# A change to a kernel

A Trainium2 kernel in Tile. Each change is traced through the code before it is run; then its result is given, and at the end why.

## The inputs

The reference program's inputs, by name, type and shape:

~~~text
L0_attn_a_x: float32 [4, 512, 128]
L0_attn_a_W: float32 [400, 128]
L0_attn_b_Wi: float32 [128, 128]
L0_attn_b_Wf: float32 [128, 128]
L0_attn_b_Wg: float32 [128, 128]
L0_attn_b_conv_i: float32 [128, 4]
L0_attn_b_conv_f: float32 [128, 4]
L0_attn_b_g_norm_weight: float32 [128]
L0_attn_b_Wo: float32 [128, 128]
L0_ffn_gate_w: float32 [8, 128]
L0_ffn_expert_bias: float32 [8]
L0_ffn_w1: float32 [8, 128, 352]
L0_ffn_w2: float32 [8, 352, 128]
L0_ffn_w3: float32 [8, 128, 352]
~~~

## The kernel

This version passes the check below.

~~~python
from contextlib import ExitStack
import concourse.bass as bass
import concourse.tile as tile
from concourse import mybir
from concourse.masks import make_identity
from concourse._compat import with_exitstack
FP = mybir.dt.float32
BF = mybir.dt.bfloat16
I32 = mybir.dt.int32
AF = mybir.ActivationFunctionType
ALU = mybir.AluOpType
AX = mybir.AxisListType
PSUM = bass.MemoryType.PSUM
P = 128
LN_EPS = 1e-5
ATT_EPS = 1e-7
RMS_EPS = 1e-5
NEG = -1.0e30
LOW = -3.0e38
ET = mybir.EngineType
@with_exitstack
def kernel_body(
    ctx: ExitStack,
    tc: tile.TileContext,
    x: bass.AP,
    W: bass.AP,
    Wi: bass.AP,
    Wf: bass.AP,
    Wg: bass.AP,
    conv_i: bass.AP,
    conv_f: bass.AP,
    g_norm: bass.AP,
    Wo: bass.AP,
    gate_w: bass.AP,
    expert_bias: bass.AP,
    w1: bass.AP,
    w2: bass.AP,
    w3: bass.AP,
    out: bass.AP,
):
    nc = tc.nc
    B, T, C = x.shape
    NB = T // P
    NH = W.shape[0] - 3 * C
    HS = C // NH
    HV = HS + 1
    NG = NH // 4
    NE, _, HID = w1.shape
    CK = conv_i.shape[1]
    FCH = [(f, min(P, HID - f)) for f in range(0, HID, P)]
    f0l = FCH[-1][0]
    HT = B // 2 * NB
    NS = (2 * HT * P + NE * (P - 1)) // P
    assert T == 4 * P and C == P and HS == 8
    const = ctx.enter_context(tc.tile_pool(name="const", bufs=1))
    resid = ctx.enter_context(tc.tile_pool(name="resid", bufs=B))
    lnp = ctx.enter_context(tc.tile_pool(name="ln", bufs=1))
    rp = ctx.enter_context(tc.tile_pool(name="route", bufs=1))
    ps_r = ctx.enter_context(tc.tile_pool(name="ps_r", bufs=3, space=PSUM))
    ps_1 = ctx.enter_context(tc.tile_pool(name="ps_1", bufs=1, space=PSUM))
    wnat = const.tile([P, 4, C], FP, tag="wnat", name="wnat")
    xs = []
    for b in range(B):
        xb = resid.tile([P, NB, C], FP, tag="x", name=f"x0_{b}")
        nc.sync.dma_start(out=xb, in_=x[b].rearrange("(n p) c -> p n c", p=P))
        xs.append(xb)
        if b == 0:
            nc.sync.dma_start(
                out=wnat[:, 0:3, :], in_=W[0 : 3 * C, :].rearrange("(k p) c -> p k c", p=P)
            )
            nc.sync.dma_start(out=wnat[:NH, 3, :], in_=W[3 * C : 3 * C + NH, :])
    gnat = const.tile([NE, C], FP, tag="gnat", name="gnat")
    bias8 = const.tile([P, NE], FP, tag="bias8", name="bias8")
    w13 = const.tile([P, NE, 2, HID], FP, tag="w13", name="w13")
    w2s = const.tile([P, NE, len(FCH), C], FP, tag="w2s", name="w2s")
    hw = const.tile([P, 4, C], FP, tag="hw", name="hw")
    cw = const.tile([P, 2, CK], FP, tag="cw", name="cw")
    gn = const.tile([P, 1], FP, tag="gn", name="gn")
    zero = const.tile([P, C], FP, tag="zero", name="zero")
    xg = [tc.dram_tile([NS * P, C], FP, name=f"xg_{q}") for q in range(2)]
    yg = [tc.dram_tile([NS * P, C], FP, name=f"yg_{q}") for q in range(2)]
    def later_loads():
        nc.sync.dma_start(out=gnat, in_=gate_w)
        nc.sync.dma_start(out=bias8, in_=expert_bias.partition_broadcast(P))
        nc.sync.dma_start(out=cw[:, 0, :], in_=conv_i)
        nc.sync.dma_start(out=cw[:, 1, :], in_=conv_f)
        nc.sync.dma_start(out=gn, in_=g_norm.unsqueeze(1))
        for k, w in enumerate((Wi, Wf, Wg, Wo)):
            nc.sync.dma_start(out=hw[:, k, :], in_=w)
        nc.sync.dma_start(out=w13[:, :, 0, :], in_=w1.rearrange("e c f -> c e f"))
        nc.sync.dma_start(out=w13[:, :, 1, :], in_=w3.rearrange("e c f -> c e f"))
        for k, (f0, fn) in enumerate(FCH):
            nc.sync.dma_start(
                out=w2s[:fn, :, k, :], in_=w2[:, f0 : f0 + fn, :].rearrange("e f c -> f e c")
            )
    def clear(q):
        nc.sync.dma_start(
            out=xg[q].rearrange("(n p) c -> p n c", p=P),
            in_=zero.unsqueeze(1).to_broadcast([P, NS, C]),
        )
    ident = const.tile([P, P], FP, tag="ident", name="ident")
    make_identity(nc, ident)
    ones = const.tile([P, P], FP, tag="ones", name="ones")
    nc.gpsimd.memset(ones, 1.0)
    upto = const.tile([P, P], FP, tag="upto", name="upto")
    nc.gpsimd.affine_select(
        out=upto, in_=ones, pattern=[[1, P]], compare_op=ALU.is_ge, fill=0.0,
        base=0, channel_multiplier=-1,
    )
    after = const.tile([P, P], FP, tag="after", name="after")
    nc.gpsimd.affine_select(
        out=after, in_=ones, pattern=[[-1, P]], compare_op=ALU.is_gt, fill=0.0,
        base=0, channel_multiplier=1,
    )
    negm = const.tile([P, P], FP, tag="negm", name="negm")
    nc.vector.tensor_scalar(negm, upto, -NEG, NEG, ALU.mult, ALU.add)
    negm4 = const.tile([P, 4, P], BF, tag="negm4", name="negm4")
    nc.vector.tensor_copy(negm4, negm.unsqueeze(1).to_broadcast([P, 4, P]))
    identb = const.tile([P, P], BF, tag="identb", name="identb")
    nc.vector.tensor_copy(identb, ident)
    mhalf = const.tile([P, 1], FP, tag="mhalf", name="mhalf")
    nc.vector.memset(mhalf, -0.5)
    aeps = const.tile([P, 1], FP, tag="aeps", name="aeps")
    nc.vector.memset(aeps, ATT_EPS)
    upto_b = const.tile([P, P], BF, tag="upto_b", name="upto_b")
    nc.vector.tensor_tensor(upto_b, upto, ident, ALU.subtract)
    ones_b = const.tile([P, P], BF, tag="ones_b", name="ones_b")
    nc.gpsimd.memset(ones_b, 1.0)
    kidx = const.tile([P, HT], FP, tag="kidx", name="kidx")
    jidx = const.tile([P, NS], FP, tag="jidx", name="jidx")
    nc.gpsimd.iota(
        kidx, pattern=[[P, HT]], base=0, channel_multiplier=0,
        allow_small_or_imprecise_dtypes=True,
    )
    nc.gpsimd.iota(
        jidx, pattern=[[1, NS]], base=0, channel_multiplier=0,
        allow_small_or_imprecise_dtypes=True,
    )
    nc.gpsimd.memset(w2s[HID - f0l :, :, len(FCH) - 1, :], 0.0)
    nc.gpsimd.memset(zero, 0.0)
    eidx = const.tile([P, NE], FP, tag="eidx", name="eidx")
    for e in range(NE):
        nc.gpsimd.memset(eidx[:, e : e + 1], float(e - NE))
    END = object()
    def ring(nm):
        return ps_r.tile([P, 2, T], FP, tag="r", name=nm)
    def run(stream):
        for _ in stream:
            pass
    def chain(*streams):
        for s in streams:
            yield from s
    def both(*streams):
        streams = list(streams)
        while streams:
            streams = [s for s in streams if next(s, END) is not END]
            yield
    def skip(n):
        for _ in range(n):
            yield
    def normed(xb, dst, nm):
        st = lnp.tile([P, NB, nc.vector.BN_STATS_DIM], FP, tag="st", name=f"st_{nm}", bufs=2)
        mv = lnp.tile([P, NB, nc.vector.BN_AGGR_DIM], FP, tag="mv", name=f"mv_{nm}", bufs=2)
        for n in range(NB):
            nc.vector.bn_stats(st[:, n, :], xb[:, n, :])
        for n in range(NB):
            nc.vector.bn_aggr(mv[:, n, :], st[:, n, :])
        rs = lnp.tile([P, NB], FP, tag="rs", name=f"rs_{nm}", bufs=2)
        nc.gpsimd.tensor_scalar(rs, mv[:, :, 1], LN_EPS, None, ALU.add)
        nc.gpsimd.tensor_tensor(rs, rs, mhalf[:, 0:1].to_broadcast([P, NB]), ALU.pow)
        for n in range(NB):
            nc.vector.tensor_scalar(
                dst[:, n, :], xb[:, n, :], mv[:, n, 0:1], rs[:, n : n + 1],
                ALU.subtract, ALU.mult,
            )
    def turned(dst, xn, nm):
        ps = ring(f"ps_{nm}")[:, 0, :]
        for n in range(NB):
            nc.tensor.transpose(ps[:, n * P : (n + 1) * P], xn[:, n, :], ident)
        nc.scalar.copy(dst, ps)
    gT = const.tile([P, NE], FP, tag="gT", name="gT")
    hsel = const.tile([P, NG], FP, tag="hsel", name="hsel")
    wT = const.tile([P, 4, P], FP, tag="wT", name="wT")
    wfk = const.tile([P, CK, C], FP, tag="wfk", name="wfk")
    def weights():
        pw = ring("pw")
        p4 = pw[:, 0, :].rearrange("p (k c) -> p k c", k=4)
        for k in range(3):
            nc.tensor.transpose(p4[:, k, :], wnat[:, k, :], ident)
        nc.tensor.transpose(p4[:, 3, :NH], wnat[:NH, 3, :], ident[:NH, :NH])
        nc.scalar.copy(wT[:, 0:3, :], p4[:, 0:3, :])
        nc.scalar.copy(wT[:, 3, :NH], p4[:, 3, :NH])
        nc.vector.tensor_reduce(
            hsel, ident.rearrange("p (j g d) -> p g j d", g=NG, d=HS), AX.XY, ALU.add
        )
    def later_weights():
        pw = ring("pw2")
        nc.tensor.transpose(pw[:, 0, 0:NE], gnat, ident[:NE, :NE])
        nc.vector.tensor_copy(gT, pw[:, 0, 0:NE])
        dg = rp.tile([P, CK, C], FP, tag="xn", name="dg")
        nc.gpsimd.tensor_tensor(
            dg, ident.unsqueeze(1).to_broadcast([P, CK, C]),
            cw[:, 1, :].unsqueeze(2).to_broadcast([P, CK, C]), ALU.mult,
        )
        yield
        pc = ring("pc")[:, 0, :]
        nc.tensor.matmul(pc, ones, dg, start=True, stop=True)
        nc.vector.tensor_tensor(
            wfk, pc.rearrange("p (k c) -> p k c", k=CK),
            hw[:, 1, :].unsqueeze(1).to_broadcast([P, CK, C]), ALU.mult,
        )
        yield
    def attention(first_half_done):
        ctx_a = ExitStack()
        ap1 = ctx_a.enter_context(tc.tile_pool(name="a1", bufs=1))
        ap2 = ctx_a.enter_context(tc.tile_pool(name="a2", bufs=2))
        od = ps_1.tile([P, T], FP, tag="od", name="od")
        oo = ps_1.tile([P, T], FP, tag="oo", name="oo")[:, 0 : (NB - 1) * P]
        nc.vector.memset(od, 0.0)
        nc.vector.memset(oo, 0.0)
        gst = []
        for k in range(2):
            gs = ap1.tile([P, 4, T], BF, tag=f"gs{k}", name=f"gs{k}")
            gt = ap1.tile([P, 4, T], BF, tag=f"gt{k}", name=f"gt{k}")
            nc.gpsimd.memset(gs, 1.0)
            nc.gpsimd.memset(gt, -1.0)
            gst.append((gs, gt))
        pairs = [(i, j) for j in range(NB - 1) for i in range(j + 1, NB)]
        NF = NB - 1
        made = {}
        def gates(b):
            xn = ap1.tile([P, NB, C], FP, tag="xn", name=f"xn_a{b}")
            normed(xs[b], xn, f"a{b}")
            yield
            xnT = ap1.tile([P, T], FP, tag="xnT", name=f"xnT_{b}")
            turned(xnT, xn, f"a{b}")
            yield
            pr = ring(f"pr_{b}")
            for n in range(NB):
                cols = slice(n * P, (n + 1) * P)
                nc.tensor.matmul(
                    pr[:, 0, n * NH : (n + 1) * NH], xnT[:, cols], wT[:, 3, :NH],
                    start=True, stop=True,
                )
            for n in range(NB):
                cols = slice(n * P, (n + 1) * P)
                nc.tensor.matmul(pr[:, 1, cols], xnT[:, cols], wT[:, 2, :], start=True, stop=True)
            r = pr[:, 0, 0 : NB * NH]
            lq = ap1.tile([P, NB * NH], FP, tag="lq", name=f"lq_{b}")
            rneg = ap1.tile([P, NB * NH], FP, tag="rneg", name=f"rneg_{b}")
            nc.vector.tensor_scalar(lq, r, 0.0, None, ALU.min)
            nc.vector.scalar_tensor_tensor(rneg, lq, 2.0, r, ALU.mult, ALU.subtract)
            nc.scalar.activation(rneg, rneg, AF.Exp)
            nc.scalar.activation(rneg, rneg, AF.Ln, bias=ones[:, 0:1])
            v = ap2.tile([P, NB, NH, HV], FP, tag="v", name=f"v_{b}", bufs=3)
            nc.gpsimd.memset(v[:, :, :, HS:HV], 1.0)
            nc.scalar.copy(
                v.rearrange("p n h w -> p (n h) w")[:, :, 0:HS],
                pr[:, 1, :].rearrange("p (n h d) -> p (n h) d", n=NB, d=HS),
            )
            yield
            nc.vector.tensor_tensor(lq, lq, rneg, ALU.subtract)
            pp = ring(f"pqk_{b}")
            for w in range(2):
                nc.tensor.matmul(pp[:, w, :], wT[:, w, :], xnT, start=True, stop=True)
            qT = ap2.tile([P, T], FP, tag="qT", name=f"qT_{b}")
            nc.scalar.copy(qT, pp[:, 0, :])
            kf = ap2.tile([P, T], FP, tag="kf", name=f"kf_{b}")
            nc.vector.tensor_copy(kf, pp[:, 1, :])
            yield
            pg = ring(f"pG_{b}")
            n0, n1, n2 = NB * NH, NF * NH, (NF - 1) * NH
            pe = pg[:, 0, 0 : n0 + n1 + n2]
            nc.tensor.matmul(pe[:, 0:n0], upto, lq, start=True, stop=True)
            nc.tensor.matmul(pe[:, n0 : n0 + n1], after, lq[:, 0:n1], start=True, stop=True)
            nc.tensor.matmul(pe[:, n0 + n1 :], ones, lq[:, NH : NH + n2], start=True, stop=True)
            G3 = ap1.tile([P, 3, NB * NH], BF, tag="G3", name=f"G3_{b}")
            rest = ap1.tile([P, NB * NH], FP, tag="rest", name=f"rest_{b}")
            nc.vector.tensor_copy(
                G3[:, 0, :].rearrange("p (g j n) -> p g j n", g=NG, n=NB),
                pe[:, 0:n0].rearrange("p (n j g) -> p g j n", n=NB, g=NG),
            )
            nc.vector.tensor_tensor(
                rest.rearrange("p (g j n) -> p g j n", g=NG, n=NB),
                pe[:, 0:n0].rearrange("p (n j g) -> p g j n", n=NB, g=NG),
                G3[:, 0, :].rearrange("p (g j n) -> p g j n", g=NG, n=NB), ALU.subtract,
            )
            nc.vector.tensor_copy(G3[:, 1, :], rest)
            nc.vector.tensor_tensor(G3[:, 2, :], rest, G3[:, 1, :], ALU.subtract)
            ab = ap2.tile([P, NF * NH + n1 + n2], FP, tag="ab", name=f"ab_{b}")
            nc.scalar.activation(ab, pe[:, NH:], AF.Exp)
            yield
            pt3 = ring(f"pg3_{b}")[0 : NB * NH, 0, 0 : 3 * P].rearrange("p (r t) -> p r t", r=3)
            for k in range(3):
                nc.tensor.matmul(pt3[:, k, :], G3[:, k, :], identb, start=True, stop=True)
            GT = ap1.tile([NB * NH, 3, P], BF, tag="GT", name=f"GT_{b}")
            nc.scalar.copy(GT, pt3)
            gd = tc.dram_tile([NB * NH, 3, P], BF, name=f"gd_{b}")
            nc.sync.dma_start(out=gd, in_=GT)
            gs, gt = gst[b % 2]
            for g in range(NG):
                rows = gd[4 * NB * g : 4 * NB * (g + 1)].rearrange("m r t -> r m t")
                for r0, dst in ((0, gs), (3, gt)):
                    nc.sync.dma_start(
                        out=dst[32 * g + r0 : 32 * g + r0 + 3].rearrange(
                            "p j (n t) -> p (j n) t", t=P
                        ),
                        in_=rows,
                    )
            o = ap2.tile([P, len(pairs), NH, HV], FP, tag="vo", name=f"vo_{b}")
            a3 = ab.rearrange("p (k h) -> p k h", h=NH)
            for k, (i, j) in enumerate(pairs):
                if i == j + 1:
                    src, by = v[:, j, :, :], NF + j
                else:
                    src, by = o[:, k - 1, :, :], 2 * NF + i - 2
                nc.gpsimd.tensor_tensor(
                    o[:, k, :, :], src, a3[:, by, :].unsqueeze(2).to_broadcast([P, NH, HV]),
                    ALU.mult,
                )
            yb = ap2.tile([P, NB, NH, HV], FP, tag="yb", name=f"yb_{b}")
            made[b] = (qT, kf, v, o, a3, yb)
            yield
        def absolute(dst, src):
            nc.vector.tensor_scalar(
                dst.bitcast(I32), src.bitcast(I32), 0x7FFFFFFF, None, ALU.bitwise_and
            )
        ROUND = (
            ((0, 0, 4),),
            ((1, 1, 3), (3, 3, 1)),
            ((2, 2, 2),),
        )
        AT = {(t, 0): (0, t * P) for t in range(NB)}
        AT.update({(1, 1): (1, 0), (2, 1): (1, P), (3, 1): (1, 2 * P), (3, 3): (1, 3 * P)})
        AT.update({(2, 2): (2, 0), (3, 2): (2, P)})
        def keys(b, g):
            kT = ap2.tile([P, T], FP, tag="kT", name=f"kT_{b}_{g}")
            nc.gpsimd.tensor_scalar(kT, made[b][1], hsel[:, g : g + 1], None, ALU.mult)
            return kT
        def decay(b, g, half, dec):
            gs, gt = gst[b % 2]
            pd = ring(f"pd_{b}_{g}_{half}")
            for k in range(2):
                i = 2 * half + k
                nc.tensor.matmul(pd[:, k, :], identb, negm4, start=True, stop=False)
                for hh in range(4):
                    r, t = slice(32 * g, 32 * g + 6), slice(i * P, (i + 1) * P)
                    nc.tensor.matmul(
                        pd[:, k, hh * P : (hh + 1) * P], gs[r, hh, t], gt[r, hh, t],
                        start=False, stop=(hh == 3),
                    )
            nc.scalar.activation(
                dec[:, 2 * half : 2 * half + 2, :, :],
                pd.rearrange("p k (h t) -> p k h t", h=4), AF.Exp,
            )
        def scores(b, g, qT, kT, rnd):
            sp = [ring(f"s_{b}_{g}_{rnd}_{pair}") for pair in range(2)]
            n = 0
            for s, t0, tn in ROUND[rnd]:
                for hh in range(4):
                    r = slice(32 * hh, 32 * hh + 32)
                    nc.tensor.matmul(
                        sp[hh // 2][:, hh % 2, n : n + tn * P], kT[r, s * P : (s + 1) * P],
                        qT[r, t0 * P : (t0 + tn) * P], start=True, stop=True,
                    )
                n += tn * P
            pas = []
            for pair in range(2):
                pa = ap2.tile([P, 2, n], FP, tag=f"p{rnd}{pair}", name=f"p_{b}_{g}_{rnd}_{pair}")
                absolute(pa, sp[pair][:, :, 0:n])
                pas.append(pa)
            return pas
        def squared(pas):
            for pa in pas:
                nc.scalar.activation(pa, pa, AF.Square, bias=aeps)
        def faded(pas, rnd, dec):
            for pair, pa in enumerate(pas):
                hs = slice(2 * pair, 2 * pair + 2)
                if rnd == 1:
                    d = pa.rearrange("p u (k c) -> p u k c", c=P)[:, :, 0::3, :]
                    e = dec[:, 1::2, hs, :].rearrange("p k u c -> p u k c")
                else:
                    d, e = pa[:, :, 0:P], dec[:, rnd, hs, :]
                nc.gpsimd.tensor_tensor(d, d, e, ALU.mult)
        def values(g, v, o, tiles, jobs):
            for i, j in jobs:
                rnd, c = AT[i, j]
                for hh in range(4):
                    h = NG * hh + g
                    rows = slice(32 * hh, 32 * hh + HV)
                    p = tiles[rnd][hh // 2][:, hh % 2, c : c + P]
                    if i == j:
                        nc.tensor.matmul(
                            od[rows, i * P : (i + 1) * P], v[:, i, h, :], p,
                            start=True, stop=True,
                        )
                    else:
                        nc.tensor.matmul(
                            oo[rows, (i - 1) * P : i * P], o[:, pairs.index((i, j)), h, :], p,
                            start=(j == 0), stop=(j == i - 1),
                        )
        def sums(b, g):
            oos = ap2.tile([P, (NB - 1) * P], FP, tag="oos", name=f"oos_{b}_{g}")
            nc.vector.tensor_copy(oos, oo)
            ods = ap2.tile([P, T], FP, tag="ods", name=f"ods_{b}_{g}")
            nc.scalar.copy(ods, od)
            return oos, ods
        def outputs(b, g, ab, yb, oos, ods):
            pt = ring(f"pt_{b}_{g}").rearrange("p k (n c) -> p (k n) c", c=P)
            for i in range(NB - 1):
                nc.tensor.transpose(pt[:, NB + i, :], oos[:, i * P : (i + 1) * P], ident)
            for i in range(NB):
                nc.tensor.transpose(pt[:, i, :], ods[:, i * P : (i + 1) * P], ident)
            pt = pt.rearrange("p n (h w) -> p n h w", h=4)
            yo = ap1.tile([P, NB - 1, 4, HV], FP, tag="yo", name=f"yo_{b}_{g}")
            nc.vector.tensor_tensor(
                yo, pt[:, NB : 2 * NB - 1, :, 0:HV],
                ab[:, 0 : NB - 1, g::NG].unsqueeze(3).to_broadcast([P, NB - 1, 4, HV]),
                ALU.mult,
            )
            nc.vector.tensor_copy(yb[:, 0, g::NG, :], pt[:, 0, :, 0:HV])
            nc.vector.tensor_tensor(yb[:, 1:, g::NG, :], pt[:, 1:NB, :, 0:HV], yo, ALU.add)
        def finish(b, yb):
            rc = ap1.tile([P, NB * NH], FP, tag="rc", name=f"rc_{b}")
            y = yb.rearrange("p n h w -> p (n h) w")
            nc.vector.reciprocal(rc, y[:, :, HS])
            nc.vector.tensor_tensor(
                y[:, :, 0:HS], y[:, :, 0:HS],
                rc.unsqueeze(2).to_broadcast([P, NB * NH, HS]), ALU.mult,
            )
            x4 = xs[b].rearrange("p n (h d) -> p (n h) d", d=HS)
            nc.vector.tensor_tensor(x4, x4, y[:, :, 0:HS], ALU.add)
        steps = [(b, g) for b in range(B) for g in range(NG)]
        NST = len(steps)
        kts, decs, got = {}, {}, {}
        nexts = [gates(b) for b in range(1, B)]
        run(gates(0))
        later_loads()
        for _ in range(3):
            next(nexts[0])
        second = iter(())
        def decays(n):
            decs[n] = ap2.tile([P, NB, 4, P], FP, tag="dec", name=f"dec_{n}")
            for half in range(2):
                decay(*steps[n], half, decs[n])
        kts[0] = keys(*steps[0])
        for n in range(NST + 2):
            on, prev = n < NST, 0 <= n - 1 < NST
            b, g = steps[min(n, NST - 1)]
            if n + 1 < NST:
                kts[n + 1] = keys(*steps[n + 1])
            tiles = got[n] = {}
            if on:
                tiles[0] = scores(b, g, made[b][0], kts[n], 0)
                squared(tiles[0])
            if prev:
                vb, vg = steps[n - 1]
                v, o = made[vb][2:4]
                values(vg, v, o, got[n - 1], ((0, 0), (1, 0), (2, 0), (1, 1), (2, 1)))
            if on:
                tiles[1] = scores(b, g, made[b][0], kts[n], 1)
                squared(tiles[1])
                if n == 0:
                    decays(0)
                faded(tiles[0], 0, decs[n])
            if n >= 2 * NG + 2:
                next(second, None)
            if prev:
                values(vg, v, o, got[n - 1], ((3, 0), (3, 1), (2, 2), (3, 2), (3, 3)))
            if on:
                tiles[2] = scores(b, g, made[b][0], kts[n], 2)
            if prev:
                copied = sums(vb, vg)
            if n + 1 < NST:
                decays(n + 1)
            if n >= 2 * NG + 2:
                next(second, None)
            if on:
                squared(tiles[2])
                for r in (1, 2):
                    faded(tiles[r], r, decs[n])
            if n >= 2:
                tb, tg = steps[n - 2]
                outputs(tb, tg, *made[tb][4:6], *last)
                if tg == NG - 1:
                    finish(tb, made[tb][5])
            if prev:
                last = copied
            for k, sd in enumerate(nexts):
                if NG * k - 3 <= n < NG * k + 3:
                    next(sd, None)
            if n == NG:
                second = chain(later_weights(), skip(3), first_half_done())
                clear(0)
                clear(1)
            if n >= NG:
                next(second, None)
        run(second)
        ctx_a.close()
    def seqs(q):
        return list(range(q * B // 2, (q + 1) * B // 2))
    dummy = const.tile([P, 1], FP, tag="dummy", name="dummy")
    def route(gen, q, got):
        nm = f"{gen}_{q}"
        xn = rp.tile([P, HT, C], FP, tag="xn", name=f"xn_{nm}")
        bs = seqs(q)
        for k, b in enumerate(bs):
            normed(xs[b], xn[:, k * NB : (k + 1) * NB, :], f"f{nm}_{k}")
            yield
        xnT = rp.tile([P, HT, P], FP, tag="xnT", name=f"xnT_{nm}")
        for k in range(len(bs)):
            turned(
                xnT[:, k * NB : (k + 1) * NB, :].rearrange("p n t -> p (n t)"),
                xn[:, k * NB : (k + 1) * NB, :], f"{nm}_{k}",
            )
            yield
        pl = ring(f"pl_{nm}")[:, 0, 0 : HT * NE].rearrange("p (n e) -> p n e", e=NE)
        for n in range(HT):
            nc.tensor.matmul(pl[:, n, :], xnT[:, n, :], gT, start=True, stop=True)
        def small(tag, dt=FP):
            return rp.tile([P, HT, NE], dt, tag=tag, name=f"{tag}_{nm}")
        def col(tag, dt=FP):
            return rp.tile([P, HT], dt, tag=tag, name=f"{tag}_{nm}")
        def wide(c):
            return c.unsqueeze(2).to_broadcast([P, HT, NE])
        def each(c):
            return c.unsqueeze(1).to_broadcast([P, HT, NE])
        sc, key, hot1, hot2, tmp = (small(t) for t in ("sc", "key", "hot1", "hot2", "tmp"))
        hot = small("hot", BF)
        mx = col("mx")
        yield
        nc.vector.tensor_reduce(mx, pl, AX.X, ALU.max)
        nc.vector.tensor_tensor(sc, pl, wide(mx), ALU.subtract)
        nc.scalar.activation(sc, sc, AF.Exp)
        yield
        nc.vector.tensor_reduce(mx, sc, AX.X, ALU.add)
        nc.vector.reciprocal(mx, mx)
        nc.vector.tensor_tensor(sc, sc, wide(mx), ALU.mult)
        nc.vector.tensor_tensor(key, sc, each(bias8), ALU.add)
        best = col("best")
        for k, h in enumerate((hot1, hot2)):
            if k:
                nc.vector.scalar_tensor_tensor(key, hot1, LOW, key, ALU.mult, ALU.add)
            nc.vector.tensor_reduce(best, key, AX.X, ALU.max)
            nc.vector.tensor_tensor(tmp, key, wide(best), ALU.is_equal)
            nc.vector.tensor_tensor(tmp, tmp, each(eidx), ALU.mult)
            nc.vector.tensor_reduce(best, tmp, AX.X, ALU.min)
            nc.vector.tensor_tensor(h, wide(best), each(eidx), ALU.is_equal)
            yield
        nc.vector.tensor_tensor(hot, hot1, hot2, ALU.add)
        yield
        pp = ring(f"pp_{nm}")[:, 0, 0 : (HT + 1) * NE].rearrange("p (n e) -> p n e", e=NE)
        for n in range(HT):
            for m in range(n):
                nc.tensor.matmul(
                    pp[:, n, :], ones_b, hot[:, m, :], start=(m == 0), stop=False
                )
            nc.tensor.matmul(pp[:, n, :], upto_b, hot[:, n, :], start=(n == 0), stop=True)
        for m in range(HT):
            nc.tensor.matmul(
                pp[:, HT, :], ones_b, hot[:, m, :], start=(m == 0), stop=(m == HT - 1)
            )
        xk = []
        for k, h in enumerate((hot1, hot2)):
            nc.vector.tensor_tensor(tmp, sc, h, ALU.mult)
            nc.vector.tensor_reduce(mx, tmp, AX.X, ALU.add)
            t = rp.tile([P, HT, C], FP, tag=f"xk{k}", name=f"xk{k}_{nm}")
            nc.vector.tensor_tensor(t, xn, mx.unsqueeze(2).to_broadcast([P, HT, C]), ALU.mult)
            xk.append(t)
            yield
        cmp_ = rp.tile([P, NE, HT], FP, tag="cmp", name=f"cmp_{nm}")
        nc.vector.tensor_tensor(
            cmp_, pp[:, HT, :].unsqueeze(2).to_broadcast([P, NE, HT]),
            kidx.unsqueeze(1).to_broadcast([P, NE, HT]), ALU.is_gt,
        )
        nb = rp.tile([P, NE], FP, tag="nb", name=f"nb_{nm}")
        nc.vector.tensor_reduce(nb, cmp_, AX.X, ALU.add)
        end = rp.tile([P, NE], FP, tag="end", name=f"end_{nm}")
        nc.vector.tensor_tensor_scan(end, ones[:, 0:NE], nb, 0.0, ALU.mult, ALU.add)
        nc.vector.tensor_tensor(nb, end, nb, ALU.subtract)
        place = small("place")
        nc.vector.scalar_tensor_tensor(
            place, each(nb), float(P), pp[:, 0:HT, :], ALU.mult, ALU.add
        )
        slots = []
        for k, h in enumerate((hot1, hot2)):
            nc.vector.tensor_tensor(tmp, place, h, ALU.mult)
            nc.vector.tensor_reduce(mx, tmp, AX.X, ALU.add)
            t = rp.tile([P, HT], I32, tag=f"slot{k}", name=f"slot{k}_{nm}", bufs=2)
            nc.vector.tensor_copy(t, mx)
            slots.append(t)
        yield
        past = rp.tile([P, NS, NE], FP, tag="past", name=f"past_{nm}")
        nc.vector.tensor_tensor(
            past, jidx.unsqueeze(2).to_broadcast([P, NS, NE]),
            end.unsqueeze(1).to_broadcast([P, NS, NE]), ALU.is_ge,
        )
        ex = rp.tile([P, NS], FP, tag="ex", name=f"ex_{nm}")
        nc.vector.tensor_reduce(ex, past, AX.X, ALU.add)
        offs = rp.tile([P, (NS + 1) // 2 * 2, 2], I32, tag="offs", name=f"offs_{nm}", bufs=2)
        nc.vector.memset(offs, 0)
        for k, step in enumerate((2 * HID, len(FCH) * C)):
            nc.vector.tensor_scalar(
                offs[:, 0:NS, k], ex, float(NE - 1), float(step), ALU.min, ALU.mult
            )
        puts = []
        for n in range(HT):
            for k in range(2):
                put = nc.gpsimd.indirect_dma_start(
                    out=xg[q], out_offset=bass.IndirectOffsetOnAxis(
                        ap=slots[k][:, n : n + 1], axis=0),
                    in_=xk[k][:, n, :], in_offset=None,
                )
                nc.gpsimd.memset(dummy, 0.0)
                tc.declare_no_dep(
                    put.ins, group=f"put_{nm}", reason="no two tokens have the same place"
                )
                tc.add_to_no_dep_group(f"put_{nm}", put.ins)
                puts.append(put.ins)
                yield
        got.extend((slots, offs, puts))
    def expert_pools():
        fp1 = ctx.enter_context(tc.tile_pool(name="f1", bufs=1))
        fp2 = ctx.enter_context(tc.tile_pool(name="f2", bufs=2))
        HP = len(FCH) * P
        NHB = 4
        hs_ = []
        for k in range(NHB):
            h = fp1.tile([P, HP], FP, tag=f"h{k}", name=f"h{k}")
            nc.gpsimd.memset(h[:, HID:], 0.0)
            hs_.append(h)
        GR = 4
        loaded = {}
        def load(gen, q, got, u):
            n = min(GR, NS - u * GR)
            t = fp2.tile([P, GR, C], FP, tag="xb", name=f"xb_{gen}_{q}_{u}", bufs=3)
            ld = nc.sync.dma_start(
                out=t[:, 0:n, :],
                in_=xg[q][u * GR * P : (u * GR + n) * P, :].rearrange("(n p) c -> p n c", p=P),
            )
            for put in got[2]:
                tc.add_manual_dep(
                    ld.ins, put.name,
                    mybir.DependencyInfo(mybir.DependencyClass.Sync, mybir.DependencyReason.DATA),
                    reason="every row is in its place",
                )
            loaded[gen, q, u] = t
        def blocks(gen, q, got, side, ahead=None):
            nm = f"{gen}_{q}"
            slots, offs, puts = got
            w13f = w13.rearrange("p e w f -> p (e w f)")
            w2f = w2s.rearrange("p e k c -> p (e k c)")
            xT, hT, reg, yb = {}, {}, {}, {}
            def turn_x(u):
                n = min(GR, NS - u * GR)
                pt = ring(f"px_{nm}_{u}")[:, 0, :].rearrange("p (n c) -> p n c", c=C)
                for k in range(n):
                    nc.tensor.transpose(pt[:, k, :], loaded[gen, q, u][:, k, :], ident)
                t = fp2.tile([P, GR, P], FP, tag="xT", name=f"xT_{nm}_{u}")
                nc.vector.tensor_copy(t[:, 0:n, :], pt[:, 0:n, :])
                for k in range(n):
                    xT[u * GR + k] = t[:, k, :]
            def first(j):
                if j % 2 == 0:
                    why = "the expert was limited to the last"
                    _, vals = nc.values_load_multi_w_load_instructions(
                        offs[0:1, j : j + 2, :].rearrange("p j k -> p (j k)"),
                        engines=[ET.PE], min_val=0, max_val=(NE - 1) * 2 * HID,
                        skip_runtime_bounds_check_because=why,
                    )
                    for k in range(2):
                        reg[j + k] = tuple(
                            nc.s_assert_within(
                                vals[2 * k + w], 0, (NE - 1) * step,
                                skip_runtime_bounds_check_because=why,
                            )
                            for w, step in enumerate((2 * HID, len(FCH) * C))
                        )
                ph = ring(f"ph_{nm}_{j}")
                for w in range(2):
                    nc.tensor.matmul(
                        ph[:, w, 0:HID], xT[j], w13f[:, bass.ds(reg[j][0] + w * HID, HID)],
                        start=True, stop=True,
                    )
                sl = fp2.tile([P, HID], FP, tag="sl", name=f"sl_{nm}_{j}")
                nc.scalar.activation(sl, ph[:, 0, 0:HID], AF.Silu)
                nc.vector.tensor_tensor(
                    hs_[j % NHB][:, 0:HID], sl, ph[:, 1, 0:HID], ALU.mult
                )
            def turn_h(j):
                pt = ps_1.tile([P, T], FP, tag="od", name=f"pt_{nm}_{j}")[:, 0:HP]
                for k in range(len(FCH)):
                    cols = slice(k * P, (k + 1) * P)
                    nc.tensor.transpose(pt[:, cols], hs_[j % NHB][:, cols], ident)
                hT[j] = fp2.tile([P, HP], FP, tag="hT", name=f"hT_{nm}_{j}")
                nc.scalar.copy(hT[j], pt)
            def second(j):
                py = ps_1.tile([P, T], FP, tag="oo", name=f"py_{nm}_{j}")[:, 0:C]
                for k in range(len(FCH)):
                    nc.tensor.matmul(
                        py, hT[j][:, k * P : (k + 1) * P],
                        w2f[:, bass.ds(reg[j][1] + k * C, C)],
                        start=(k == 0), stop=(k == len(FCH) - 1),
                    )
                u, n = j // GR, j % GR
                if n == 0:
                    yb[u] = fp2.tile([P, GR, C], FP, tag="yb", name=f"yb_{nm}_{u}")
                nc.scalar.copy(yb[u][:, n, :], py)
                if n == GR - 1 or j == NS - 1:
                    nc.sync.dma_start(
                        out=yg[q][u * GR * P : (j + 1) * P, :].rearrange("(n p) c -> p n c", p=P),
                        in_=yb[u][:, 0 : n + 1, :],
                    )
            groups = (NS + GR - 1) // GR
            for u in range(2):
                if (gen, q, u) not in loaded:
                    load(gen, q, got, u)
            turn_x(0)
            for j in range(NS + 3):
                if j % GR == 0 and j // GR + 2 < groups:
                    load(gen, q, got, j // GR + 2)
                if j < NS:
                    first(j)
                if j % GR == 1 and j // GR + 1 < groups:
                    turn_x(j // GR + 1)
                if 2 <= j <= NS + 1:
                    turn_h(j - 2)
                if j >= 3:
                    second(j - 3)
                next(side, None)
                if j == NS - 2 and ahead is not None and ahead[2]:
                    for u in range(2):
                        load(*ahead, u)
        def combine(gen, q, got, i, store):
            nm = f"{gen}_{q}_{i}"
            slots, b = got[0], seqs(q)[i]
            yk = [
                fp1.tile([P, NB, C], FP, tag=f"yk{k}{i}", name=f"yk{k}_{nm}") for k in range(2)
            ]
            for n in range(NB):
                for k in range(2):
                    c = i * NB + n
                    nc.gpsimd.indirect_dma_start(
                        out=yk[k][:, n, :], out_offset=None, in_=yg[q],
                        in_offset=bass.IndirectOffsetOnAxis(ap=slots[k][:, c : c + 1], axis=0),
                    )
                    yield
            yield from skip(0 if store else 1)
            for k in range(2):
                nc.vector.tensor_tensor(xs[b], xs[b], yk[k], ALU.add)
            if store:
                nc.sync.dma_start(out=out[b].rearrange("(n p) c -> p n c", p=P), in_=xs[b])
            yield
        return load, blocks, combine
    def recurrence_pools():
        hp = ctx.enter_context(tc.tile_pool(name="h", bufs=1))
        PAD = CK - 1
        def hgrn(b):
            xn = hp.tile([P, NB, C], FP, tag="xn", name=f"xn_h{b}")
            normed(xs[b], xn, f"h{b}")
            yield
            xnT = hp.tile([P, PAD + T], FP, tag="xnT", name=f"xnT_h{b}")
            nc.gpsimd.memset(xnT[:, 0:PAD], 0.0)
            turned(xnT[:, PAD:], xn, f"h{b}")
            yield
            pf = ring(f"pf_{b}")
            for k in range(CK):
                nc.tensor.matmul(
                    pf[:, 0, :], wfk[:, k, :], xnT[:, k : k + T],
                    start=(k == 0), stop=(k == CK - 1),
                )
            nc.tensor.matmul(pf[:, 1, :], hw[:, 0, :], xnT[:, PAD:], start=True, stop=True)
            def full(tag):
                return hp.tile([P, T], FP, tag=tag, name=f"{tag}_{b}", bufs=2)
            raw = hp.tile([P, PAD + T], FP, tag="raw", name=f"raw_{b}", bufs=2)
            nc.gpsimd.memset(raw[:, 0:PAD], 0.0)
            nc.scalar.copy(raw[:, PAD:], pf[:, 1, :])
            fg, si, sg, om, o, o2, acc = (
                full(t) for t in ("fg", "si", "sg", "om", "o", "o2", "acc")
            )
            nc.scalar.activation(fg, pf[:, 0, :], AF.Tanh, scale=0.5)
            yield
            nc.gpsimd.tensor_scalar(om, fg, -0.5, 0.5, ALU.mult, ALU.add)
            nc.gpsimd.tensor_scalar(fg, fg, 0.5, 0.5, ALU.mult, ALU.add)
            nc.vector.tensor_scalar(acc, raw[:, 0:T], cw[:, 0, 0:1], None, ALU.mult)
            nc.vector.scalar_tensor_tensor(
                acc, raw[:, 1 : 1 + T], cw[:, 0, 1:2], acc, ALU.mult, ALU.add
            )
            pg = ring(f"pg_{b}")[:, 0, :]
            nc.tensor.matmul(pg, hw[:, 2, :], xnT[:, PAD:], start=True, stop=True)
            yield
            for k in range(2, CK):
                nc.vector.scalar_tensor_tensor(
                    acc, raw[:, k : k + T], cw[:, 0, k : k + 1], acc, ALU.mult, ALU.add
                )
            nc.scalar.activation(sg, pg, AF.Silu)
            yield
            nc.scalar.activation(si, acc, AF.Silu)
            nc.gpsimd.tensor_tensor(si, si, om, ALU.mult)
            yield
            yield
            nc.vector.tensor_tensor_scan(o, fg, si, 0.0, ALU.mult, ALU.add)
            nc.scalar.activation(o2, o, AF.Square)
            yield
            nc.vector.scalar_tensor_tensor(sg, o, gn, sg, ALU.mult, ALU.mult)
            yield
            pss = ring(f"pss_{b}")
            for n in range(NB):
                cols = slice(n * P, (n + 1) * P)
                nc.tensor.matmul(
                    pss[:, 0, n : n + 1], o2[:, cols], ones[:, 0:1], start=True, stop=True
                )
            for n in range(NB):
                cols = slice(n * P, (n + 1) * P)
                nc.tensor.matmul(pss[:, 1, cols], sg[:, cols], hw[:, 3, :], start=True, stop=True)
            ym = hp.tile([P, NB, C], FP, tag="ym", name=f"ym_{b}", bufs=2)
            nc.scalar.copy(ym, pss[:, 1, :].rearrange("p (n c) -> p n c", c=C))
            rr = hp.tile([P, NB], FP, tag="rr", name=f"rr_{b}", bufs=2)
            nc.vector.tensor_scalar(rr, pss[:, 0, 0:NB], 1.0 / C, RMS_EPS, ALU.mult, ALU.add)
            nc.gpsimd.tensor_tensor(rr, rr, mhalf[:, 0:1].to_broadcast([P, NB]), ALU.pow)
            yield
            yield
            for n in range(NB):
                nc.vector.scalar_tensor_tensor(
                    xs[b][:, n, :], ym[:, n, :], rr[:, n : n + 1], xs[b][:, n, :],
                    ALU.mult, ALU.add,
                )
            yield
        return hgrn
    with tc.manual_schedule():
        nc.scalar.preload_act_table_set("natural_log_exp_and_others")
        gots = {(gen, q): [] for gen in (1, 2) for q in range(2)}
        weights()
        attention(lambda: route(1, 0, gots[1, 0]))
        load, blocks, combine = expert_pools()
        hgrn = recurrence_pools()
        def go(gen, q, side, ahead=None):
            blocks(gen, q, gots[gen, q], side, ahead and (*ahead, gots[ahead]))
        def then(gen, q, go_on):
            got = gots[gen, q]
            b0, b1 = seqs(q)
            if go_on:
                yield from both(
                    chain(combine(gen, q, got, 0, False), hgrn(b0)),
                    chain(skip(2 * NB), combine(gen, q, got, 1, False), hgrn(b1)),
                )
                yield from route(gen + 1, q, gots[gen + 1, q])
            else:
                yield from combine(gen, q, got, 0, True)
                yield from combine(gen, q, got, 1, True)
        s = route(1, 1, gots[1, 1])
        go(1, 0, s, (1, 1))
        run(s)
        s = then(1, 0, True)
        go(1, 1, s, (2, 0))
        run(s)
        s = then(1, 1, True)
        go(2, 0, s, (2, 1))
        run(s)
        s = then(2, 0, False)
        go(2, 1, s)
        run(s)
        run(then(2, 1, False))
_INS = [
    "L0_attn_a_x", "L0_attn_a_W", "L0_attn_b_Wi", "L0_attn_b_Wf", "L0_attn_b_Wg",
    "L0_attn_b_conv_i", "L0_attn_b_conv_f", "L0_attn_b_g_norm_weight", "L0_attn_b_Wo",
    "L0_ffn_gate_w", "L0_ffn_expert_bias", "L0_ffn_w1", "L0_ffn_w2", "L0_ffn_w3",
]
_OUTS = [((4, 512, 128), "float32")]
def kernel(**inputs):
    import numpy as _np
    import concourse.bacc as _bacc
    import concourse.tile as _tile
    from concourse import mybir as _mybir
    from concourse.bass_utils import run_bass_kernel_spmd as _run
    nc = _bacc.Bacc("TRN2", target_bir_lowering=False, num_devices=1)
    arrays, args = {}, []
    for name in _INS:
        a = _np.ascontiguousarray(inputs[name])
        arrays[f"in_{name}_dram"] = a
        args.append(nc.dram_tensor(f"in_{name}_dram", a.shape, _mybir.dt.from_np(a.dtype), kind="ExternalInput").ap())
    for i, (shape, dtype) in enumerate(_OUTS):
        dt = _mybir.dt.from_np(_np.dtype(dtype))
        args.append(nc.dram_tensor(f"out_{i}_dram", shape, dt, kind="ExternalOutput").ap())
    with _tile.TileContext(nc) as tc:
        kernel_body(tc, *args)
    r = _run(nc, [arrays], core_ids=[0])
    got = tuple(r.results[0][f"out_{i}_dram"] for i in range(len(_OUTS)))
    return got[0]
~~~

## The check

Each version is built for the chip and then run in the instruction-level simulator with its race detector on. The run must end, and the outputs must be finite and agree with the reference within bounds. A version can fail by a data race, a semaphore race, a deadlock, NaN or inf, wrong values, a read of memory that it has not written, or a refusal by the build. The simulator fills memory that was never written with NaN and refuses most reads of bytes that still belong to an earlier tile. Tile gives a tile its slot at its first write; tiles of one tag take their slots in the order in which the code first writes them, while other ready work may be reordered; a deadlock over slots is found when the kernel is built. The race detector takes semaphore waits and drains, with what follows from them, as order. Queue order serves between TensorE's matmuls and transposes, except in the row-tile case below; on another engine it does not order a compute instruction's write after an earlier compute instruction's read, whatever the distance. It also counts as data races, when nothing orders them, two engines on one PSUM bank and 32-partition quadrant, reads included; two matmuls from different row tiles of one tiling mode into one bank and quadrant; and two Pool instructions in which different Q7 cores both read or both write the same 16 partitions, the cores being counted from each operand's start partition. A wait on an engine's compute instruction covers its earlier compute instructions. Most reads of SBUF or PSUM bytes last written under another tensor's name are refused, padding included.

## Change 1, to the kernel above

~~~diff
--- before.py
+++ after.py
@@ -168,11 +168,13 @@
         rs = lnp.tile([P, NB], FP, tag="rs", name=f"rs_{nm}", bufs=2)
         nc.gpsimd.tensor_scalar(rs, mv[:, :, 1], LN_EPS, None, ALU.add)
         nc.gpsimd.tensor_tensor(rs, rs, mhalf[:, 0:1].to_broadcast([P, NB]), ALU.pow)
+        yield
         for n in range(NB):
             nc.vector.tensor_scalar(
                 dst[:, n, :], xb[:, n, :], mv[:, n, 0:1], rs[:, n : n + 1],
                 ALU.subtract, ALU.mult,
             )
+        yield
     def turned(dst, xn, nm):
         ps = ring(f"ps_{nm}")[:, 0, :]
         for n in range(NB):
@@ -222,16 +224,13 @@
         for k in range(2):
             gs = ap1.tile([P, 4, T], BF, tag=f"gs{k}", name=f"gs{k}")
             gt = ap1.tile([P, 4, T], BF, tag=f"gt{k}", name=f"gt{k}")
-            nc.gpsimd.memset(gs, 1.0)
-            nc.gpsimd.memset(gt, -1.0)
             gst.append((gs, gt))
         pairs = [(i, j) for j in range(NB - 1) for i in range(j + 1, NB)]
         NF = NB - 1
         made = {}
         def gates(b):
             xn = ap1.tile([P, NB, C], FP, tag="xn", name=f"xn_a{b}")
-            normed(xs[b], xn, f"a{b}")
-            yield
+            yield from normed(xs[b], xn, f"a{b}")
             xnT = ap1.tile([P, T], FP, tag="xnT", name=f"xnT_{b}")
             turned(xnT, xn, f"a{b}")
             yield
@@ -265,6 +264,7 @@
                 nc.tensor.matmul(pp[:, w, :], wT[:, w, :], xnT, start=True, stop=True)
             qT = ap2.tile([P, T], FP, tag="qT", name=f"qT_{b}")
             nc.scalar.copy(qT, pp[:, 0, :])
+            yield
             kf = ap2.tile([P, T], FP, tag="kf", name=f"kf_{b}")
             nc.vector.tensor_copy(kf, pp[:, 1, :])
             yield
@@ -298,17 +298,21 @@
             gd = tc.dram_tile([NB * NH, 3, P], BF, name=f"gd_{b}")
             nc.sync.dma_start(out=gd, in_=GT)
             gs, gt = gst[b % 2]
+            other = nc.scalar if b == 0 else nc.sync
             for g in range(NG):
                 rows = gd[4 * NB * g : 4 * NB * (g + 1)].rearrange("m r t -> r m t")
-                for r0, dst in ((0, gs), (3, gt)):
-                    nc.sync.dma_start(
+                for r0, dst, dma in ((0, gs, nc.sync), (3, gt, other)):
+                    dma.dma_start(
                         out=dst[32 * g + r0 : 32 * g + r0 + 3].rearrange(
                             "p j (n t) -> p (j n) t", t=P
                         ),
                         in_=rows,
                     )
+            yb = ap2.tile([P, NB, NH, HV], FP, tag="yb", name=f"yb_{b}")
             o = ap2.tile([P, len(pairs), NH, HV], FP, tag="vo", name=f"vo_{b}")
             a3 = ab.rearrange("p (k h) -> p k h", h=NH)
+            made[b] = (qT, kf, v, o, a3, yb)
+            yield
             for k, (i, j) in enumerate(pairs):
                 if i == j + 1:
                     src, by = v[:, j, :, :], NF + j
@@ -318,9 +322,8 @@
                     o[:, k, :, :], src, a3[:, by, :].unsqueeze(2).to_broadcast([P, NH, HV]),
                     ALU.mult,
                 )
-            yb = ap2.tile([P, NB, NH, HV], FP, tag="yb", name=f"yb_{b}")
-            made[b] = (qT, kf, v, o, a3, yb)
-            yield
+                if k % 2:
+                    yield
         def absolute(dst, src):
             nc.vector.tensor_scalar(
                 dst.bitcast(I32), src.bitcast(I32), 0x7FFFFFFF, None, ALU.bitwise_and
@@ -424,26 +427,41 @@
             rc = ap1.tile([P, NB * NH], FP, tag="rc", name=f"rc_{b}")
             y = yb.rearrange("p n h w -> p (n h) w")
             nc.vector.reciprocal(rc, y[:, :, HS])
+            yield
             nc.vector.tensor_tensor(
                 y[:, :, 0:HS], y[:, :, 0:HS],
                 rc.unsqueeze(2).to_broadcast([P, NB * NH, HS]), ALU.mult,
             )
+            yield
             x4 = xs[b].rearrange("p n (h d) -> p (n h) d", d=HS)
             nc.vector.tensor_tensor(x4, x4, y[:, :, 0:HS], ALU.add)
+            yield
         steps = [(b, g) for b in range(B) for g in range(NG)]
         NST = len(steps)
         kts, decs, got = {}, {}, {}
-        nexts = [gates(b) for b in range(1, B)]
-        run(gates(0))
+        ahead = [gates(b) for b in range(B)]
+        ends, second = [], iter(())
+        next(ahead[0])
+        for k in range(2):
+            nc.gpsimd.memset(gst[k][0], 1.0)
+            nc.gpsimd.memset(gst[k][1], -1.0)
+        while 0 not in made:
+            next(ahead[0])
+        kts[0] = keys(*steps[0])
         later_loads()
-        for _ in range(3):
-            next(nexts[0])
-        second = iter(())
+        def point(n, k):
+            for b, st in enumerate(ahead):
+                if NG * (b - 1) - 3 <= n < NG * b and (n < NG or k % 2):
+                    next(st, None)
+            if k % 2 == 0:
+                for st in ends:
+                    next(st, None)
+            if n > 2 * NG + 1 or (n, k) == (2 * NG + 1, 3):
+                next(second, None)
         def decays(n):
             decs[n] = ap2.tile([P, NB, 4, P], FP, tag="dec", name=f"dec_{n}")
             for half in range(2):
                 decay(*steps[n], half, decs[n])
-        kts[0] = keys(*steps[0])
         for n in range(NST + 2):
             on, prev = n < NST, 0 <= n - 1 < NST
             b, g = steps[min(n, NST - 1)]
@@ -457,24 +475,23 @@
                 vb, vg = steps[n - 1]
                 v, o = made[vb][2:4]
                 values(vg, v, o, got[n - 1], ((0, 0), (1, 0), (2, 0), (1, 1), (2, 1)))
+            point(n, 0)
             if on:
                 tiles[1] = scores(b, g, made[b][0], kts[n], 1)
                 squared(tiles[1])
                 if n == 0:
                     decays(0)
                 faded(tiles[0], 0, decs[n])
-            if n >= 2 * NG + 2:
-                next(second, None)
             if prev:
                 values(vg, v, o, got[n - 1], ((3, 0), (3, 1), (2, 2), (3, 2), (3, 3)))
+            point(n, 1)
             if on:
                 tiles[2] = scores(b, g, made[b][0], kts[n], 2)
             if prev:
                 copied = sums(vb, vg)
             if n + 1 < NST:
                 decays(n + 1)
-            if n >= 2 * NG + 2:
-                next(second, None)
+            point(n, 2)
             if on:
                 squared(tiles[2])
                 for r in (1, 2):
@@ -483,18 +500,17 @@
                 tb, tg = steps[n - 2]
                 outputs(tb, tg, *made[tb][4:6], *last)
                 if tg == NG - 1:
-                    finish(tb, made[tb][5])
+                    ends.append(finish(tb, made[tb][5]))
             if prev:
                 last = copied
-            for k, sd in enumerate(nexts):
-                if NG * k - 3 <= n < NG * k + 3:
-                    next(sd, None)
+            point(n, 3)
             if n == NG:
-                second = chain(later_weights(), skip(3), first_half_done())
+                run(later_weights())
+                second = first_half_done()
                 clear(0)
                 clear(1)
-            if n >= NG:
-                next(second, None)
+        for st in ends:
+            run(st)
         run(second)
         ctx_a.close()
     def seqs(q):
@@ -505,8 +521,7 @@
         xn = rp.tile([P, HT, C], FP, tag="xn", name=f"xn_{nm}")
         bs = seqs(q)
         for k, b in enumerate(bs):
-            normed(xs[b], xn[:, k * NB : (k + 1) * NB, :], f"f{nm}_{k}")
-            yield
+            yield from normed(xs[b], xn[:, k * NB : (k + 1) * NB, :], f"f{nm}_{k}")
         xnT = rp.tile([P, HT, P], FP, tag="xnT", name=f"xnT_{nm}")
         for k in range(len(bs)):
             turned(
@@ -757,8 +772,7 @@
         PAD = CK - 1
         def hgrn(b):
             xn = hp.tile([P, NB, C], FP, tag="xn", name=f"xn_h{b}")
-            normed(xs[b], xn, f"h{b}")
-            yield
+            yield from normed(xs[b], xn, f"h{b}")
             xnT = hp.tile([P, PAD + T], FP, tag="xnT", name=f"xnT_h{b}")
             nc.gpsimd.memset(xnT[:, 0:PAD], 0.0)
             turned(xnT[:, PAD:], xn, f"h{b}")
~~~

### Trace

1. The hunks, in order.
- `normed`: becomes a generator with two yields (tags `st`, `mv`, `rs`, bufs=2).
- `attention`: the `gs`/`gt` memsets leave the loop over `gst`.
- `gates`: uses `yield from normed`, and gains a yield between `qT` and `kf`.
- `gates`: the `gt` reload goes to `nc.scalar` for b=0. `made[b]` and a yield move before the six products into `o` (tag `vo`), which now yield after k=1, 3, 5.
- `finish`: becomes a generator with three yields.
- Driver: `ahead` has four generators, `gst` memsets follow the first `next`, and `point(n, k)` advances `ahead`, `ends` and `second`.
- Loop: four `point` calls per trip, `finish` is appended to `ends`, `later_weights` is run whole at n=4, and `ends` is drained at the end.
- `route` and `hgrn`: use `yield from normed`.

2. `normed`: does every caller now iterate it? The callers are `gates`, `route` and `hgrn`, and all use `yield from`. The first segment writes `mv` and `rs`, the second reads them. The three `yield from` lines close this.

3. `gst` memsets: are the bytes written before `gs[r, hh, t]` is read? After the first `next(ahead[0])`, `nc.gpsimd.memset(gst[k][0], 1.0)` and its pair cover both k. The reload DMAs come in segment 8 of `gates(0)`, later in the text. Tile tracks the write-after-write, and each memset covers the full tile. For b=0 the `gt` DMA is issued from ACT, and the Trainium skill's page "DMA: Bandwidth & Descriptors" lists plain copies from SP or ACT as HWDGE. Legal.

4. Segments of `gates`, B=4, NB=4, NG=4. The yields are:
- 1 after `rs`
- 2 after the normalised rows
- 3 after `turned`
- 4 after `v`
- 5 after `qT`
- 6 after `kf`
- 7 after `ab`
- 8 after `made[b]`
- 9, 10, 11 after product pairs

The six products into `o` therefore lie wholly after yield 8.

5. Who finishes `gates(0)`? `while 0 not in made: next(ahead[0])` stops at yield 8, since `made[0]` is set just before it. After that only `point` advances `ahead`. Its test is `NG * (b - 1) - 3 <= n < NG * b`, which for b=0 is -7 <= n < 0. The trips begin at n=0, so the test is false on every one. No other line names `ahead[0]`, and the drain at the end runs `ends` and `second` only. The products of batch 0 are never emitted, so tile `vo_0` is never written.

6. Is `vo_0` read? At n=1, `values(vg, v, o, got[0], ((0, 0), (1, 0), ...))` takes `o = made[0][3]`, and job (1, 0) uses `o[:, pairs.index((i, j)), h, :]` as the stationary operand. That is a read of a tile that has no write at all. It would be either an unwritten read or a refusal about a tile without a slot. This is one certain fault.

7. The other windows.
- b=1: -3 <= n < 4, all four points for n=0 to 3. Segments 1-4 fall at n=0, 5-8 at n=1, 9-11 at n=2.
- b=2: 1 <= n < 8, with every point open while n < 4. Segments 1-4 fall at n=1, 5-8 at n=2, 9-11 at n=3.
- b=3: 5 <= n < 12, odd points only. Segments 1-2 at n=5, 3-4 at n=6, 5-6 at n=7, 7-8 at n=8, 9-10 at n=9, 11 at n=10. `made[3]` exists before `keys(*steps[12])` at n=11.

8. Single-buffer tags between b=1 and b=2: `lq_1` is last read in segment 7 at point (1,2), and `lq_2` is written in segment 4 at point (1,3), so the order holds. `xnT_1` is last read at (1,0) and `xnT_2` written at (1,2). These close.

9. Reload of `gst[0]` for b=2: segment 8 falls at point (2,3). `decays(3)`, the last reader for batch 0, is written at n=2 before `point(n, 2)`. It closes by that order.

10. Tag `qT` sits in `ap2` with bufs=2, so `qT_2` needs the slot of `qT_0`. `qT_2` is first written by `nc.scalar.copy(qT, pp[:, 0, :])` in segment 5, at point (2,0). `qT_0` is read by `scores(b, g, made[b][0], ...)` for steps 0 to 3, that is, through n=3. Does the copy come before the last reads? Yes: rounds 1 and 2 of n=2 and all three rounds of n=3 follow it in the text. Before the change segment 4 of `gates(2)` fell at the end of n=4, after the last read.

11. Can the wait be met? The ACT copy of `qT_2` waits for PE's scores of step 3. Behind it on ACT, in the written order under `tc.manual_schedule()`, stand `squared(tiles[1])` of n=2 and the `Exp` of `decays(3)`. PE must first pass the `decays(3)` matmuls and `values` of n=3, which read `tiles[0]` to `tiles[2]` of step 2 after `squared`. The `squared` instructions of `tiles[1]` and `tiles[2]` stand behind the blocked copy. PE waits on ACT and ACT on PE: a cycle over a slot.

12. Tag `vo`, bufs=2: `vo_2` is first written at (3,0). Had `vo_0` been written, its readers would run until `values` of step 3 at n=4, another early claim. `kf_2` is at (2,1), after `keys(*steps[3])` at the head of n=2, so `kf` closes.

13. `finish` as a generator: for batch 0 it is appended at n=5, and its segments run at (6,0), (6,2) and later even points. `rc` has bufs=1, and batches finish four trips apart, so no overlap. `route(1, 0)` reads `xs[0]` and `xs[1]`. Batch 1 is appended at n=9, before its `point(n, 3)`. `second` starts at (9,3), and `xs[0]` is finished by n=7. `xs[1]` is finished at (10,0), (10,2) and (11,0). The first two `next(second)` calls normalise `xs[0]`, and the third, at (10,1), takes `bn_stats` of `xs[1]` before `x4` is added at (11,0). That read sees the old value and would give wrong numbers, but only in a kernel that runs.

14. Weighing. Three faults stand: batch 0's products are missing, `qT_2` claims its slot before the last reads of `qT_0`, and `route` reads `xs[1]` early. All three are certain in the text. The early read shows only at comparison. The unwritten `vo_0` would show as an unwritten read in the simulator unless the builder refuses it earlier. The slot cycle is found while the kernel is built, ahead of any run, so a deadlock is the likelier first report, with the unwritten read next.

Verdict before the run: it deadlocks (chance of passing: 2 in 100).

### Result

The version deadlocked.

~~~text
DeadlockException: Deadlock detected!
Tile qT_2_648 (needed by I-649, InstTensorCopy from kernel.py::266) is waiting for a slot of tag 'qT' of pool 'a2' (bufs=2); all of that tag's slots are held by qT_0_219, qT_1_448.
Tile pd_0_3_0_707 (needed by I-708, InstMatmult from kernel.py::348) is waiting for a slot of tag 'r' of pool 'ps_r' (bufs=3); all of that tag's slots are held by pqk_2_645, s_0_2_2_0_692, s_0_2_2_1_693.
If the tiles on a line above must be live at the same time, raise bufs= for their tag or give some of them another tag.
  line 899, in kernel: with _tile.TileContext(nc) as tc:
~~~

## Trying a fix

Steps 10 and 11 found it: `qT_2_648` at I-649 finds `qT_0_219` and `qT_1_448` live, while `pd_0_3_0_707` waits behind `pqk_2_645`. The same slip recurs in `ab_3`, claimed at (8,1) before `outputs` at n=9. Steps 5 and 13 name two further faults, mended too.

~~~diff
--- before.py
+++ after.py
@@ -452,10 +452,10 @@
         def point(n, k):
             for b, st in enumerate(ahead):
-                if NG * (b - 1) - 3 <= n < NG * b and (n < NG or k % 2):
+                if NG * (b - 1) - 1 <= n <= NG * b and (b < 2 or k % 2):
                     next(st, None)
             if k % 2 == 0:
                 for st in ends:
                     next(st, None)
-            if n > 2 * NG + 1 or (n, k) == (2 * NG + 1, 3):
+            if n > 2 * NG + 2 or (n == 2 * NG + 2 and k > 1):
                 next(second, None)
         def decays(n):
~~~

Batch 2 now puts `qT_2` at (5,1), `ab_2` at (6,1), `made[2]` at (6,3) and its last products at (8,1), before `values` at n=9; batch 3 follows four trips later. Batch 0's products fall at n=0. `route` reads `xs[1]` at (11,0), behind `finish`. `pqk_3` leaves its ring slot at (9,3), before `route` holds one. The remaining risk is a hidden slot or order fault elsewhere in the new yields. Chance of passing: 86 in 100.

The patched version passed the check.

The pass bears out the new windows and later start of `second` together; the runs never tried either line alone, nor the faults of steps 5 and 13 or the early `ab` claims, and the patched version was not run on a chip. It cures the slot fault by moving the claims. It gives up `gates(2)` overlapping trips 1 and 2, `gates(3)` overlapping trips 5 and 6, and three points of `second`. No printed place is left to mend.

## Why change 1 failed

The deciding rule comes from the check's stated slot rule and the message: a tile takes its slot at its first write, and a slot is free only after the last use of the tile that held it. Before the change `gates(2)` advanced once a trip from n=1. Its `qT` copy came at the end of n=4, after the scores of step 3, and its `ab` write at the end of n=5, after `outputs` of step 3.

On a chip. The build stops while the instructions are being ordered, so no program exists and nothing reaches a chip.

The trace in hindsight. Steps 10 and 11 decided it and hold. The trace did not foresee the `r` ring's part, where one tile of `gates(2)` keeps a slot while its copy waits.

It also missed tag `ab`, bufs=2: `ab_2` is first written at (2,2), while `outputs` reads `ab_0` until n=5, so the three faults of step 14 are not all. `qT_3` at (7,1) likewise precedes the last scores of step 7. In the patched version these writes fall at (6,1) for `ab_2` and (9,1) for `qT_3`.

Steps 5 and 6, `vo_0` never written, and step 13's early read of `xs[1]` were hidden by the deadlock and never shown by a run. The patched version alters both: the window of batch 0 now includes n=0, and `second` starts at (10,2), so its third segment follows the last segment of `finish` at (11,0).

To carry over. When a generator that fills rotating tiles is advanced earlier, find for each tag the trip of the new first write and the trip of the last use of the tile `bufs` generations before. Check that the write comes later in the order, or else that nothing which this last use needs is held behind the waiting write.
